# A change to a kernel

A Trainium2 kernel in raw Bass. Each change is traced through the code before it is run; then its result is given, and at the end why.

## The inputs

The reference program's inputs, by name, type and shape:

~~~text
L0_attn_x: float32 [8, 1024, 256]
L0_attn_W_in: float32 [256, 1024]
L0_attn_W_conv: float32 [512, 3]
L0_attn_W_x: float32 [512, 48]
L0_attn_W_dt: float32 [16, 512]
L0_attn_b_dt: float32 [512]
L0_attn_A_log: float32 [512, 16]
L0_attn_D_param: float32 [512]
L0_attn_W_out: float32 [512, 256]
L0_ffn_router_w: float32 [8, 256]
L0_ffn_wg: float32 [8, 256, 1024]
L0_ffn_wu: float32 [8, 256, 1024]
L0_ffn_wd: float32 [8, 1024, 256]
~~~

## The kernel

This version passes the check below. Parts that the changes do not touch are left out, as marked.

~~~python
from contextlib import ExitStack
import concourse.bass as bass
from concourse import mybir
F32 = mybir.dt.float32
F32R = mybir.dt.float32r
BF16 = mybir.dt.bfloat16
F16 = mybir.dt.float16
I32 = mybir.dt.int32
U32 = mybir.dt.uint32
U16 = mybir.dt.uint16
ACT = mybir.ActivationFunctionType
ALU = mybir.AluOpType
AX = mybir.AxisListType
P = 128
BATCH, SEQ, DM = 8, 1024, 256
TOK = BATCH * SEQ
DI, NST, RANK = 512, 16, 16
XD = RANK + 2 * NST
CL = 512
CHUNKS = TOK // CL
DT = DI // P
LT = CL // P
KD = DM // P
TILES = TOK // P
TG, TI = 4, TOK // P // 4
EPS = 1e-5
HIGH_BITS = -1 << 12
EXP_AND_LOG = "natural_log_exp_and_others"
NE, FF = 8, 1024
CAP = max(1, int(1.25 * TOK / NE))
LB = 2
N_TAPS = 3
GATE = [f"r{t}" for t in range(DT)]
FRONT = ["xd", "ud0", "ud1", "cT"] + [f"d{t}" for t in range(DT)]
RAW = [f"u{t}" for t in range(DT)]
# ... lines 36 to 45 stand in the diff
           "lg": (0, 57, 57, 61, 62)}
READ_AT = {"r0": 3, "r1": 5, "C0": 4, "C1": 11, "r2": 9, "r3": 14, "xd": 25, "cT": 27, "u0": 37, "d0": 29, "d1": 34,
           "d2": 37, "d3": 40, "u1": 45, "ud0": 48, "u2": 54, "xt0": 52, "xt1": 54, "ud1": 57, "u3": 63, "lg": 63}
BEFORE_TURN = ('C0', 'cT', 'd0', 'o1', 'r0', 'r3', 'u3', 'ud0', 'ud1')
O_BLOCKS = ((2, 3), (0, 1))
SLOTS = NST * DT
SUM_LATE_AT = 24
SEED_AT, ACC_READ_AT = (7, 9), (7, 9)
SILU_AT, EXP_AT, LN_AT, NORM_AT, GATE_AT = 19, (42, 46), (49, 50), (40, 44, 45, 47), {5: 1, 6: 0}
SMALL_AT, ADD_AT, DU_AT = 9, 15, 15
DBU = [n % 3 for n in range(NST - 1)] + [1]
DBU_BACK = [next(k for k in range(1, NST) if DBU[(n - k) % NST] == DBU[n]) for n in range(NST)]
CARRY_ORDER = [n - DBU_BACK[n] for n in range(3, NST)] + [(n - DBU_BACK[n]) % NST for n in range(3)]
CARRY_HELD = NST - 2
FIRST_DECAY_AT = 59
BG = 2
GROUPS = NST // BG
LEAD_FILLS = 12
LEAD_READS = 0
FIRST = [f"v{t}" for t in range(DT)]
FIRST_FILL_AT = {"v0": (0, 0, 0, 0, 0, 0, 2), "v1": (1, 0, 0, 0, 1, 2, 3), "v2": (0, 2, 2, 3, 3, 4, 5), "v3": (1, 5,
                 6, 6, 8, 8, 9), "r0": (0, 6, 11), "r1": (0, 11, 13), "r2": (1, 12, 14), "r3": (0, 16, 16), "xd":
                 (0, 20, 21, 22, 24), "u0": (1, 21, 22, 24, 27, 27, 28), "cT": (0, 28), "d0": (1, 32), "d1": (0,
                 32), "d2": (1, 33), "u1": (1, 38, 38, 40, 41, 42, 46), "d3": (0, 35), "ud0": (0, 46), "u2": (1, 46,
                 49, 50, 52, 52, 54), "ud1": (0, 51), "u3": (0, 55, 56, 59, 60, 61, 62)}
FIRST_READ_AT = {"r0": 12, "r1": 15, "r2": 16, "r3": 18, "xd": 27, "cT": 30, "u0": 31, "d0": 33, "d1": 35, "d2": 37,
                 "u1": 48, "d3": 39, "ud0": 51, "u2": 62, "ud1": 54, "u3": 63, "v0": 3, "v1": 4, "v2": 6, "v3": 13}
FIRST_SILU_AT, FIRST_EXP_AT, FIRST_LN_AT = 20, (42, 44), (47, 48)
class Stage:
    def __init__(self, c, parity, main, front, raw, close):
        self.c, self.parity, self.other = c, parity, 1 - parity
        self.main, self.front, self.raw, self.close = main, front, raw, close
        self.last = close and not main
        first = isinstance(c, int) and c == 0
        fill_at = {**FILL_AT, **FIRST_FILL_AT} if first else FILL_AT
        self.fill_at = dict(sorted(fill_at.items(), key=lambda x: x[1][1]))
        self.read_at = {**READ_AT, **FIRST_READ_AT} if first else READ_AT
        self.silu_at = FIRST_SILU_AT if first else SILU_AT
        self.exp_at, self.ln_at = (FIRST_EXP_AT, FIRST_LN_AT) if first else (EXP_AT, LN_AT)
        self.soft_order = sorted(self.exp_at + self.ln_at)
        self.fills = [n for n in self.fill_at if n in GATE and main or n in FRONT and front or n in RAW and raw
                      or n in (CLOSE_LAST if self.last else CLOSE) and close or n in FIRST]
    def base(self):
        first = LEAD_FILLS + len(FIRST) + len(GATE) + len(FRONT) + len(RAW)
        if not isinstance(self.c, int) or 1 <= self.c < CHUNKS - 1:
            return self.c * len(FILL_AT) + (first - len(FILL_AT))
        if self.c < 1:
            return LEAD_FILLS
        last = first + len(FILL_AT) * (CHUNKS - 2) - len(RAW)
        return last + (len(GATE) + len(CLOSE) if self.c == CHUNKS else 0)
    def nth_full(self, name):
        return self.base() + sorted(self.fills, key=lambda x: (self.fill_at[x][-1], x not in BEFORE_TURN)).index(name)
    def base_read(self):
        k = len(VECTOR_READ)
        if not isinstance(self.c, int):
            first = LEAD_READS + len(FIRST) + len(GATE) + len(FRONT) + len(RAW)
            return self.c * (len(FILL_AT) - k) + (first - len(FILL_AT) + k)
        return self.base() - (LEAD_FILLS - LEAD_READS) - max(0, self.c - 1) * k
    def nth_read(self, name):
        read = [x for x in self.fills if x not in VECTOR_READ]
        return self.base_read() + sorted(read, key=lambda x: self.read_at[x]).index(name)
    def wait_bank(self, pe, name, ring_read, rows_summed, scanned):
        same = [x for x in self.fills if self.fill_at[x][0] == self.fill_at[name][0]]
        k = same.index(name)
        if k and same[k - 1] in VECTOR_READ:
            pe.wait_ge(rows_summed, self.c * LT - (LB if same[k - 1] == "o0" else 0))
        else:
            wait_over(pe, ring_read, self.nth_read(same[k - 1]) + 1 if k else self.base_read())
        late = [x for x in same if self.fill_at[x][1] > EARLY_SLOT]
        if self.main and self.fill_at[name][0] == EARLY_BANK and late and name == late[0]:
            pe.wait_ge(scanned, self.c * SLOTS + EARLY_SLOT + 1)
    def early_bank_free(self):
        used = [x for x in self.fills if self.fill_at[x][0] == EARLY_BANK and x in self.read_at
                and self.read_at[x] <= EARLY_AT]
        return self.nth_read(max(used, key=lambda x: self.read_at[x])) + 1 if used else self.base_read()
    def da_bank_free(self, slot):
        return self.c * SLOTS + slot - (3 if slot == EARLY_SLOT + 2 else 1)
    def state_before(self, n, back):
        if n >= back:
            return (self.c * NST + (n - back), n - back, self.parity) if self.main else None
        before_ran = self.close
        return (self.c * NST + (n - back), n - back + NST, self.other) if before_ran else None
def over_chunks(eng, emit):
    emit(Stage(0, 0, True, True, True, False))
    for c in range(1, CHUNKS - 3):
        emit(Stage(c, c % 2, True, True, True, True))
    emit(Stage(CHUNKS - 3, 1, True, True, True, True))
    emit(Stage(CHUNKS - 2, 0, True, True, False, True))
    emit(Stage(CHUNKS - 1, 1, True, False, False, True))
    emit(Stage(CHUNKS, 0, False, False, False, True))
def wait_over(eng, semaphore, value):
    if not isinstance(value, int) or value > 0:
        eng.wait_ge(semaphore, value)
def attention(nc, a, dram, k, logits, ident):
    with ExitStack() as ctx:
# ... lines 141 to 168 left out
        yacc = [sb(f"yacc{i}", [P, LB, DI]) for i in range(2)]
# ... lines 170 to 197 left out
        acc_bank = [ctx.enter_context(nc.psum_tensor(f"acc{i}", [P, DT, P], F32)) for i in range(LB)]
# ... lines 199 to 220 left out
        ring_full = sem("ring_full")
        ring_read = sem("ring_read")
# ... lines 223 to 230 left out
        da_ready = sem("da_ready")
# ... lines 232 to 246 left out
        rows_measured = sem("rows_measured")
# ... lines 248 to 250 left out
        shift_ready = sem("shift_ready")
# ... lines 252 to 270 left out
        LEAD = ["e0", "e1", "e2", "e3", "xd", "ud0", "d0", "d1", "d2", "d3", "cT", "ud1"]
        acc_flat = [acc[:].rearrange("p t q -> p (t q)") for acc in acc_bank]
        lead_bank = {"e0": acc_flat[0], "e1": acc_flat[1], "e2": hd_bank, "e3": w2_bank, "xd": gen_bank[0],
                     "ud0": gen_bank[1], "d0": da_bank[0], "d1": da_bank[1], "d2": acc_flat[0], "d3": acc_flat[1],
                     "cT": hd_bank, "ud1": w2_bank}
# ... lines 276 to 282 left out
        def _(sp):
# ... lines 284 to 305 left out
            def chunk(s):
# ... lines 307 to 315 left out
                if s.main and s.front:
                    r3_full, next_column = value(s.nth_full("r3") + 1), value(c * HALF_PADDED + (HALF_PADDED + 1 + parity))
                if s.front:
                    xd_read = value(s.nth_read("xd") + 1)
                if s.close:
                    shifted = value(c)
                for g in range(GROUPS):
# ... lines 323 to 335 left out
                    if g == 6 and s.main:
                        if s.close:
                            sp.wait_ge(shift_ready, shifted)
# ... lines 339 to 352 left out
        def _(pool):
# ... lines 354 to 361 left out
            def chunk(s):
                c, parity, other = s.c, s.parity, s.other
                for n in range(NST):
                    if n in GATE_AT and s.close and not s.last:
                        half = GATE_AT[n]
                        if half == 1:
                            pool.wait_ge(gate_ready, c)
                            pool.wait_ge(acc_read, c * LB)
# ... lines 370 to 374 left out
                    if n == SMALL_AT and s.close and not s.last:
# ... lines 376 to 382 left out
                        nc.gpsimd.tensor_tensor(shift[:], minus_mean[:], rstd[:], ALU.mult).then_inc(shift_ready, 1)
# ... lines 384 to 429 left out
            def scale_last(h):
                rows = slice(O_BLOCKS[h][0], O_BLOCKS[h][0] + LB)
                before = CHUNKS - 1
                pool.wait_ge(moments_ready, before * LT + (h + 1) * LB)
# ... lines 434 to 440 left out
                nc.gpsimd.tensor_tensor(shift[:, rows], minus_mean[:, rows], rstd[:, rows], ALU.mult
                                        ).then_inc(shift_ready, 1)
# ... lines 443 to 446 left out
        def _(act):
# ... lines 448 to 466 left out
                for t in range(h * (DT // 2), (h + 1) * (DT // 2)):
                    act.wait_ge(lead_relu, t + 1)
                    nc.scalar.activation(tmp[:, t, :], lead_bank[f"d{t}"][:], ACT.Abs, bias=b_dt[:, t:t + 1]
                                         ).then_inc(lead_abs, 1)
                act.wait_ge(lead_abs, (h + 1) * (DT // 2))
                nc.scalar.activation(tmp[:, half, :], tmp[:, half, :], ACT.Exp, scale=-1.0).then_inc(soft_step, 1)
                act.wait_ge(soft_step, 2 * h + 1)
                nc.scalar.activation(tmp[:, half, :], tmp[:, half, :], ACT.Ln, bias=1.0).then_inc(soft_step, 1)
            act.wait_ge(ring_full, LEAD.index("ud1") + 1)
            nc.scalar.activation(yacc[0][:, 1, :], lead_bank["ud1"][:], ACT.Copy).then_inc(lead_evicted, 1)
            act.wait_ge(a_step, 2)
            def read_fill(s, name):
                c, other = s.c, s.other
                bank = gen_bank[s.fill_at[name][0]]
                act.wait_ge(ring_full, s.nth_full(name) + 1)
                what, j = name.rstrip("0123"), int(name[-1]) if name[-1].isdigit() else 0
                if what in ("u", "v"):
                    if j == 0:
                        act.wait_ge(u_ready, c + 2 if what == "u" else 1)
                    last = nc.scalar.activation(u_raw[:, j, :], bank[:], ACT.Copy)
                elif what == "r":
                    if j == 0:
                        act.wait_ge(delta_ready, c + 1)
                    last = nc.scalar.activation(tmp[:, j, :], bank[:], ACT.Copy)
                elif what == "xd":
                    act.wait_ge(b_stored, c * 16 + 16)
                    last = nc.scalar.activation(xdT[:], bank[0:XD, :], ACT.Copy)
                elif what == "ud":
                    last = nc.scalar.activation(yacc[other][:, j, :], bank[:], ACT.Copy)
                elif what == "cT":
                    if s.close:
                        act.wait_ge(summed, c * (NST * LB))
                        act.wait_ge(scaled, c * (NST * LB))
                    last = nc.scalar.activation(c_tok[other][:], bank[:, 0:LT * XD].rearrange(
                        "p (l n) -> p l n", l=LT), ACT.Copy)
                elif what == "d":
                    if j == 0:
                        act.wait_ge(gate_ready, c + 1)
                    nc.scalar.activation(tmp[:, j, :], bank[:], ACT.Abs, bias=b_dt[:, j:j + 1])
                    last = nc.scalar.activation(delta[other][:, j, :], bank[:], ACT.Relu, bias=b_dt[:, j:j + 1])
                elif what == "C":
                    last = nc.scalar.activation(yT[:, :, j * P:(j + 1) * P], bank[:].rearrange(
                        "p (t q) -> p t q", t=DT), ACT.Copy)
                elif what == "xt":
                    last = nc.scalar.activation(x1T[:, j, :], bank[:], ACT.Copy)
                else:
                    dst = logits[:, bass.ds((c - 1) * (LT * NE), LT * NE)]
                    last = nc.scalar.activation(dst, bank[:, 0:LT * NE], ACT.Copy)
                last.then_inc(ring_read, 1)
            def scale_state(state, i):
                index, n, parity = state
                act.wait_ge(w2_ready, index * LB + (i + 1))
                if not isinstance(index, int) or index >= 2:
                    act.wait_ge(acc_added, index * LB + (i - 3))
                nc.scalar.activation(hTC[(2 * n + i) % 4][:], w2_bank[:], ACT.Copy,
                                     scale=c_tok[parity][:, LB + i, RANK + NST + n:RANK + NST + n + 1]
                                     ).then_inc(scaled, 1)
            def chunk(s):
                c, parity, other = s.c, s.parity, s.other
                for slot in range(SLOTS):
                    n, t = slot // DT, slot % DT
                    if s.main:
                        if slot == 0:
                            act.wait_ge(delta_ready, c + 1)
                        if slot != EARLY_SLOT:
# ... lines 532 to 545 stand in the diff
                        nc.scalar.activation(yT[:, :, (LB + i) * P:(LB + i + 1) * P], acc_bank[i][:], ACT.Copy
                                             ).then_inc(acc_read, 1)
                    for name in s.fills:
                        if s.read_at.get(name) == slot:
                            read_fill(s, name)
                    if s.last and slot == READ_AT["C1"]:
                        act.wait_ge(top_shifted, 1)
                        nc.scalar.activation(tops["exps"], tops["shifted"], ACT.Exp).then_inc(top_exp, 1)
                    if slot == EARLY_AT and s.main:
                        en, et = EARLY_SLOT // DT, EARLY_SLOT % DT
                        wait_over(act, ring_read, s.early_bank_free())
                        nc.scalar.activation(gen_bank[EARLY_BANK][:], delta[parity][:, et, :], ACT.Exp,
                                             scale=a_neg[:, et, en:en + 1]).then_inc(da_ready, 1)
                    if slot == s.silu_at and s.main:
                        act.wait_ge(ring_read, s.nth_read("r3") + 1)
                        if s.front:
                            act.wait_ge(du_ready, c + 1)
                            act.wait_ge(seeded, c * LB + LB)
                            nc.scalar.activation(u[:], u_raw[:], ACT.Silu).then_inc(u_ready, 1)
                        wait_over(act, gated, c * 2)
                        nc.scalar.activation(gate[:], tmp[:], ACT.Silu).then_inc(gate_ready, 1)
                        nc.scalar.preload_act_table_set(EXP_AND_LOG)
                    if slot in s.exp_at and s.front:
                        h = s.exp_at.index(slot)
                        if h == 0:
                            act.wait_ge(ring_read, s.nth_read("d3") + 1)
                        half = slice(h * (DT // 2), (h + 1) * (DT // 2))
                        nc.scalar.activation(tmp[:, half, :], tmp[:, half, :], ACT.Exp, scale=-1.0
                                             ).then_inc(soft_step, 1)
                    if slot in s.ln_at and s.front:
                        h = s.ln_at.index(slot)
                        act.wait_ge(soft_step, c * 4 + (5 + s.soft_order.index(s.exp_at[h])))
                        half = slice(h * (DT // 2), (h + 1) * (DT // 2))
                        nc.scalar.activation(tmp[:, half, :], tmp[:, half, :], ACT.Ln, bias=1.0
                                             ).then_inc(soft_step, 1)
                    if slot == FIRST_DECAY_AT and s.front and parity == 0:
                        act.wait_ge(first_scaled, c // 2 + 1)
                        nc.scalar.activation(first_da[:], first_arg[:], ACT.Exp).then_inc(first_decay, 1)
                    if slot in NORM_AT and s.close and not s.last:
                        l = NORM_AT.index(slot)
                        if l == 0:
                            act.wait_ge(shift_ready, c)
                            wait_over(act, x1_stored, c * 32 - 32)
                        nc.scalar.activation(x1[:, l, :], resid[:, l, :], ACT.Identity, bias=shift[:, l:l + 1],
                                             scale=rstd[:, l:l + 1]).then_inc(x1_ready, 1)
            def close_last(h):
                first = O_BLOCKS[h][0]
                act.wait_ge(shift_ready, CHUNKS - 1 + h + 1)
                if h == 0:
                    act.wait_ge(x1_stored, (CHUNKS - 1) * 32)
                for l in O_BLOCKS[h]:
                    nc.scalar.activation(x1[:, l, :], resid[:, l, :], ACT.Identity, bias=shift[:, l:l + 1],
                                         scale=rstd[:, l:l + 1]).then_inc(x1_ready, 1)
                act.wait_ge(closing_turned, h + 1)
                nc.scalar.activation(x1T[:, :, first * P:(first + LB) * P], da_bank[h][:].rearrange(
                    "p (k q) -> p k q", k=KD), ACT.Copy).then_inc(closing_copied, 1)
            over_chunks(act, chunk)
            for h in range(len(O_BLOCKS)):
                close_last(h)
            act.wait_ge(closing_routed, 1)
            nc.scalar.activation(logits[:, (CHUNKS - 1) * LT * NE:CHUNKS * LT * NE], w2_bank[:, 0:LT * NE], ACT.Copy
                                 ).then_inc(ring_read, 1)
        @block.vector
        def _(dve):
            dve.wait_ge(consts_set, N_CONSTS)
# ... lines 611 to 617 left out
            nc.vector.tensor_tensor(k["earlier"][:], k["same_rows"][:], behind[:], ALU.mult).then_inc(table_step, 1)
# ... lines 619 to 639 left out
            dve.wait_ge(ring_full, LEAD.index("xd") + 1)
            nc.vector.tensor_copy(xdT[:], lead_bank["xd"][0:XD, :]).then_inc(lead_copied, 1)
# ... lines 642 to 645 left out
            dve.wait_ge(ring_full, LEAD.index("cT") + 1)
            nc.vector.tensor_copy(c_tok[0][:], lead_bank["cT"][:, 0:LT * XD].rearrange("p (l n) -> p l n", l=LT)
# ... lines 648 to 665 left out
            def add_state(s, state, l):
                index, n, parity = state
                dve.wait_ge(hd_ready, index * LB + (l + 1))
                if n == 0 and index == 0:
                    dve.wait_ge(lead_evicted, DT + 2)
                    dve.wait_ge(lead_copied, 2)
                elif n == 0:
                    dve.wait_ge(ring_read, s.base_read())
                else:
                    dve.wait_ge(summed, index * LB + (l - 1))
                nc.vector.scalar_tensor_tensor(
                    out=yacc[parity][:, l, :], in0=hd_bank[:],
                    scalar=c_tok[parity][:, l, RANK + NST + n:RANK + NST + n + 1],
                    in1=yacc[parity][:, l, :], op0=ALU.mult, op1=ALU.add).then_inc(summed, 1)
# ... lines 680 to 682 left out
                dve.wait_ge(ring_full, s.nth_full(name) + 1)
                wait_over(dve, x1_ready, c * LT - LT)
                for l in O_BLOCKS[int(name[1])]:
                    nc.vector.tensor_tensor(resid[:, l, :], gen_bank[s.fill_at[name][0]][:, l % 2 * DM:(l % 2 + 1) * DM],
                                            x_rows[:, l, :], ALU.add).then_inc(rows_summed, 1)
            def measure_rows(s, name):
                dve.wait_ge(rows_summed, s.c * LT - (LB if name == "o0" else 0))
                for l in O_BLOCKS[int(name[1])]:
                    nc.vector.bn_stats(stats[:, l, :], resid[:, l, :]).then_inc(rows_measured, 1)
            def aggregate_rows(s, name):
                for l in O_BLOCKS[int(name[1])]:
                    nc.vector.bn_aggr(mean_var[:, l, :], stats[:, l, :]).then_inc(moments_ready, 1)
            chain = [0]
            def link(*several):
                for ins in several:
                    chain[0] += 1
                    ins.then_inc(top_step, 1)
                dve.wait_ge(top_step, chain[0])
            def close_last(s):
                v, c = nc.vector, s.c
                scores = logits[:, 0:EARLY * NE].rearrange("p (t e) -> p t e", e=NE)
                dve.wait_ge(ring_read, Stage(CHUNKS - 1, 1, True, False, False, True).nth_read("lg") + 1)
                link(v.tensor_reduce(tops["row_max"], scores, AX.X, ALU.max))
                v.tensor_tensor(tops["shifted"], scores, tops["row_max"].to_broadcast([P, EARLY, NE]), ALU.subtract
                                ).then_inc(top_shifted, 1)
                dve.wait_ge(gate_ready, c)
                dve.wait_ge(acc_read, c * LB)
                late = slice(LB * P, LT * P)
                v.tensor_tensor(yT[:, :, late], yT[:, :, late], gate[:, :, late], ALU.mult).then_inc(gated, 1)
                dve.wait_ge(ring_read, s.nth_read("C1") + 1)
                early = slice(0, LB * P)
                v.tensor_tensor(yT[:, :, early], yT[:, :, early], gate[:, :, early], ALU.mult).then_inc(gated, 1)
                first_choice(v, link, tops, EARLY, k["first_wins"][:], scores)
                sum_rows(s, "o0")
                measure_rows(s, "o0")
                dve.wait_ge(rows_measured, c * LT - LB)
                dve.wait_ge(shift_ready, c - 1)
                aggregate_rows(s, "o0")
                dve.wait_ge(top_exp, 1)
                left_over(v, link, tops)
                sum_rows(s, "o1")
                measure_rows(s, "o1")
                dve.wait_ge(rows_measured, c * LT)
                aggregate_rows(s, "o1")
                second_choice(v, link, tops, EARLY, k["first_wins"][:])
                link(v.tensor_tensor(k["fw"][:, :, :, 0:TI - 1].rearrange("p g e i -> p i g e"),
                                     by_group(tops["equal"]), by_group(tops["key"]), ALU.add))
            def chunk(s):
                c, parity = s.c, s.parity
                for slot in range(SLOTS):
                    n, t = slot // DT, slot % DT
                    if s.main:
                        dve.wait_ge(da_ready, c * 64 + DA_ORDER.index(slot) + 1)
                        if t == 0:
                            if parity == 0:
                                dve.wait_ge(dbu_ready, c * NST + n + 1)
                            else:
                                dve.wait_ge(folded, (c - 1) // 2 * NST + n + 1)
                            done = n - DBU_BACK[n]
                            if done >= 0 or s.close:
                                dve.wait_ge(w2_ready, c * (NST * LB) + LB * done + LB)
                            if done >= 0 and parity == 0:
                                dve.wait_ge(carried, c * (NST // 2) + CARRY_ORDER.index(done) + 1)
                            if done < 0 and parity == 1:
                                dve.wait_ge(carried, c * (NST // 2) + (CARRY_ORDER.index(done + NST) + 1 - NST // 2))
# ... lines 748 to 766 stand in the diff
                        measure_rows(s, "o1")
                    if slot == SUM_LATE_AT + 1 and s.close and not s.last:
                        dve.wait_ge(rows_measured, c * LT)
                        aggregate_rows(s, "o1")
            over_chunks(dve, chunk)
            close_last(Stage(CHUNKS, 0, False, False, False, True))
        @block.tensor
        def _(pe):
            pe.wait_ge(xt_loaded, 16)
            pe.wait_ge(w_loaded, 16)
            for t in range(DT):
                for k in range(KD):
                    last = nc.tensor.matmul(lead_bank[f"e{t}"][:], w_staging[:, k, t * P:(t + 1) * P],
                                            xT[:, k, N_TAPS - 1:N_TAPS - 1 + CL], start=k == 0, stop=k == KD - 1)
                last.then_inc(ring_full, 1)
            pe.wait_ge(weights_in, N_WEIGHTS * 16)
            for t in range(DT):
                if t < DT - 1:
                    pe.wait_ge(lead_u, t + 1)
                else:
                    pe.wait_ge(u_ready, 1)
                last = nc.tensor.matmul(lead_bank["xd"][0:XD, :], w_x[:, t, :], u[:, t, :], start=t == 0, stop=t == DT - 1)
            last.then_inc(ring_full, 1)
            pe.wait_ge(diag_ready, DT)
            def lead_ud(j):
                for t in range(DT):
                    last = nc.tensor.matmul(lead_bank[f"ud{j}"][:, t * P:(t + 1) * P], u[:, t, j * P:(j + 1) * P],
                                            diag_d[:, t, :], start=True, stop=True)
                last.then_inc(ring_full, 1)
            lead_ud(0)
            pe.wait_ge(lead_copied, 1)
            for t in range(DT):
                nc.tensor.matmul(lead_bank[f"d{t}"][:], w_dt[:, t * P:(t + 1) * P], xdT[0:RANK, :], start=True, stop=True
                                 ).then_inc(ring_full, 1)
            for l in range(LT):
                last = nc.tensor.matmul(lead_bank["cT"][:, l * XD:(l + 1) * XD], xdT[:, l * P:(l + 1) * P],
                                        ident[0:XD, 0:XD], start=True, stop=True)
            last.then_inc(ring_full, 1)
            lead_ud(1)
            pe.wait_ge(late_in, N_LATE * 16)
            pe.wait_ge(taps_ready, N_TAPS)
            def fill(s, name, part):
                c, other = s.c, s.other
                bank = gen_bank[s.fill_at[name][0]]
                parts = len(s.fill_at[name]) - 1
                if part == 0:
                    s.wait_bank(pe, name, ring_read, rows_summed, scanned)
                what, j = name.rstrip("0123"), int(name[-1]) if name[-1].isdigit() else 0
                if what in ("u", "v"):
                    if j == 0 and part == 0:
                        pe.wait_ge(xt_loaded, c * 16 + 48 if what == "u" else 32)
                    if name == "v1" and part == 0:
                        pe.wait_ge(lead_evicted, DT + 1)
                    tap, k = part // KD, part % KD
                    last = nc.tensor.matmul(bank[:], w_u[:, tap, k, j * P:(j + 1) * P], xT[:, k, tap:tap + CL],
                                            start=part == 0, stop=part == parts - 1)
                elif what == "r":
                    if j == 0 and part == 0:
                        pe.wait_ge(xr_loaded, c * 16 + 16)
                    last = nc.tensor.matmul(bank[:], w_r[:, part, j * P:(j + 1) * P], xT_r[:, part, :], start=part == 0,
                                            stop=part == KD - 1)
                elif what == "xd":
                    if part == 0:
                        pe.wait_ge(u_ready, c + 2)
                    last = nc.tensor.matmul(bank[0:XD, :], w_x[:, part, :], u[:, part, :], start=part == 0,
                                            stop=part == DT - 1)
                elif what == "cT":
                    pe.wait_ge(ring_read, s.nth_read("xd") + 1)
# ... lines 835 to 841 left out
                        last = nc.tensor.matmul(bank[:, t * P:(t + 1) * P], u[:, t, j * P:(j + 1) * P],
                                                diag_d[:, t, :], start=True, stop=True)
                elif what == "C":
                    pe.wait_ge(summed, c * (NST * LB) + (j - 1))
                    for t in range(DT):
                        last = nc.tensor.transpose(bank[:, t * P:(t + 1) * P], yacc[other][:, j, t * P:(t + 1) * P],
                                                   ident[:])
                elif what == "o":
                    if part == 0:
                        pe.wait_ge(gated, c * 2 + (j - 1))
                    for l, t in [(l, t) for l in O_BLOCKS[j] for t in range(DT)][2 * part:2 * part + 2]:
                        last = nc.tensor.matmul(bank[:, l % 2 * DM:(l % 2 + 1) * DM], yT[:, t, l * P:(l + 1) * P],
                                                w_out[:, t, :], start=t == 0, stop=t == DT - 1)
                elif what == "xt":
                    if j == 0:
                        pe.wait_ge(x1_ready, c * LT)
                    for l in range(LT):
                        last = nc.tensor.transpose(bank[:, l * P:(l + 1) * P], x1[:, l, j * P:(j + 1) * P], ident[:])
                else:
                    if part == 0:
                        pe.wait_ge(ring_read, s.nth_read("xt1") + 1)
                    for k in range(KD):
                        last = nc.tensor.matmul(bank[:, part * NE:(part + 1) * NE], x1T[:, k, part * P:(part + 1) * P],
                                                w_rt[:, k, :], start=k == 0, stop=k == KD - 1)
                if part == parts - 1:
                    last.then_inc(ring_full, 1)
            def turn(state, l):
                index, n, _ = state
                if l < LB:
                    wait_over(pe, summed, index * LB + l)
                    bank, done = hd_bank, hd_ready
                else:
                    wait_over(pe, scaled, index * LB + (l - LB))
                    bank, done = w2_bank, w2_ready
                for t in range(DT):
                    last = nc.tensor.transpose(bank[:, t * P:(t + 1) * P], hst[DBU[n]][:, t, l * P:(l + 1) * P],
                                               ident[:])
                last.then_inc(done, 1)
            def accumulate(state, i):
                index, n, _ = state
                pe.wait_ge(scaled, index * LB + (i + 1))
                for t in range(DT):
                    last = nc.tensor.matmul(acc_bank[i][:, t, :], hTC[(2 * n + i) % 4][:, t * P:(t + 1) * P], ident[:],
                                            start=False, stop=n == NST - 1, is_transpose=True, skip_group_check=True)
                last.then_inc(acc_added, 1)
            def seed(s, i):
                c = s.c
                pe.wait_ge(u_ready, c + 1)
                if s.close:
                    pe.wait_ge(acc_read, c * LB + (i - 1))
                for t in range(DT):
                    last = nc.tensor.matmul(acc_bank[i][:, t, :], diag_d[:, t, :], u[:, t, (LB + i) * P:(LB + i + 1) * P],
                                            start=t == 0, stop=False, skip_group_check=True)
                last.then_inc(seeded, 1)
            def chunk(s):
                c = s.c
                for slot in range(SLOTS):
                    n, q = slot // DT, slot % DT
                    one, two = s.state_before(n, 1), s.state_before(n, 2)
                    for name in s.fills:
                        if name in BEFORE_TURN:
                            for part in [k for k, at in enumerate(s.fill_at[name][1:]) if at == slot]:
                                fill(s, name, part)
                    if slot == DT and c == 0:
                        pe.wait_ge(lead_evicted, DT + 2)
                        pe.wait_ge(lead_copied, 2)
# ... lines 908 to 914 stand in the diff
                        seed(s, SEED_AT.index(slot))
                    for name in s.fills:
                        if name not in BEFORE_TURN:
                            for part in [k for k, at in enumerate(s.fill_at[name][1:]) if at == slot]:
                                fill(s, name, part)
            def close_last(h):
                first = O_BLOCKS[h][0]
                pe.wait_ge(x1_ready, (CHUNKS - 1) * LT + (h + 1) * LB)
                for kk in range(KD):
                    for i in range(LB):
                        last = nc.tensor.transpose(da_bank[h][:, (kk * LB + i) * P:(kk * LB + i + 1) * P],
                                                   x1[:, first + i, kk * P:(kk + 1) * P], ident[:])
                last.then_inc(closing_turned, 1)
                pe.wait_ge(closing_copied, h + 1)
                for l in O_BLOCKS[h]:
                    for kk in range(KD):
                        last = nc.tensor.matmul(w2_bank[:, l * NE:(l + 1) * NE], x1T[:, kk, l * P:(l + 1) * P],
                                                w_rt[:, kk, :], start=kk == 0, stop=kk == KD - 1)
                if h == len(O_BLOCKS) - 1:
                    last.then_inc(closing_routed, 1)
            over_chunks(pe, chunk)
            for h in range(len(O_BLOCKS)):
                close_last(h)
def make_ident(nc, ident):
    with nc.semaphore("ident_step") as ident_step, nc.Block() as block:
        @block.gpsimd
        def _(pool):
            nc.gpsimd.memset(ident[:], 0.0).then_inc(ident_step, 1)
            pool.wait_ge(ident_step, 1)
            nc.gpsimd.affine_select(out=ident[:], in_=ident[:], compare_op=ALU.not_equal, fill=1.0, base=0,
                                    pattern=[[-1, P]], channel_multiplier=1).then_inc(ident_step, 1)
            pool.wait_ge(ident_step, 2)
ST = CAP // P
SJ = 2
JT = ST // SJ
CHUNK = ((0, 4), (4, 3), (7, 3))
UNITS = (2, 4, 5)
JC = len(CHUNK)
FT_ = FF // P
NS = JC * FT_
WIDE = 4 * P
LAG, HS = 3, 6
PIECE = 2 * KD * P
PIECES = FT_ + FT_ // 2
NV = 5
QT = TILES // 8
PREPARE_AT = {1: (0, 1), 2: (2, 3), 3: (4, 5), 5: (6, 7), 6: (8, 9), 7: (10, 11), 9: (12, 13)}
LIST_AT = {6: (0, 1), 7: (2, 3), 8: (4, 5), 10: (6, 7)}
READ_LIST_AT = 11
TURN_AT = {16: 0, 17: 1, 18: 2}
LATE_TURN_AT = {1: 3, 2: 4}
FIRST_TURN_AT = {1: 2, 2: 3, 3: 4}
EVICT_AT = {LAG + FT_ * (j + 1): j for j in range(JC - 1)}
EVICT_LAST_AT = LAG - 1
G = 4
NG = TILES // G
ROW_BUFFERS = 14
IN_LIST, FREE_ROWS = 5, 2
ON_ACT = [3] * NG
FIRST_NORM_AT, NORM_LAG = 5, 4
MEASURE_OWN_AT = {15: 0, 22: 1}
OWN_NORM_AT = 21
LAST = NE - 1
def weight_buffers(nc, ctx):
    def sb(name, shape, dt=F32):
        return ctx.enter_context(nc.sbuf_tensor(name, shape, dt))
# ... lines 981 to 1039 left out
def route(nc, a, k, w, logits, ident):
    with ExitStack() as ctx:
# ... lines 1042 to 1047 left out
        tops.update({name: sb(f"last_{name}", [P, LT, 1])[:] for name in TOP_THIN})
        same_expert, same_rows = k["same_expert"], k["same_rows"]
        minus_half_same, earlier = k["minus_half_same"], k["earlier"]
# ... lines 1051 to 1070 left out
        slot = sb("slot", [P, 4 * P], U16)
        bank = ctx.enter_context(nc.psum_tensor("flip", [P, 4 * P], F32))
        total = ctx.enter_context(nc.psum_tensor("total", [P, 3], F32))
        before = [ctx.enter_context(nc.psum_tensor(f"before{i}", [P, 1], F32)) for i in range(2)]
# ... lines 1075 to 1178 left out
        def _(dve):
# ... lines 1180 to 1263 left out
            link(v.tensor_scalar(slot[:], bank[:], float(P - 1), None, ALU.add))
            def flat(t):
                return t[:].rearrange("p g e i -> p (g e i)")
            mark(v.tensor_scalar(flat(k["low"]), slot[:], P - 1, None, ALU.bitwise_and))
            link(v.tensor_scalar(flat(k["high"]), slot[:], 7, None, ALU.logical_shift_right))
def experts(nc, a, k, w, dram, ident, out):
    with ExitStack() as ctx:
# ... lines 1271 to 1360 left out
        shift_ready = sem("shift_ready2")
# ... lines 1362 to 1412 left out
        def _(pool):
# ... lines 1414 to 1443 left out
            def root(k):
# ... lines 1445 to 1453 left out
                nc.gpsimd.tensor_tensor(pair_shift[k][:], pair_minus_mean[k][:], pair_rstd[k][:], ALU.mult
                                        ).then_inc(shift_ready, 1)
                normalise(2 * k)
                normalise(2 * k + 1)
            def normalise(i):
                pool.wait_ge(shift_ready, i // 2 + 1)
# ... lines 1460 to 1708 left out
        def _(act):
# ... lines 1710 to 1738 left out
            def normalise(i):
                act.wait_ge(shift_ready, i // 2 + 1)
# ... lines 1741 to 1792 left out
        def _(pe):
# ... lines 1794 to 1807 left out
            def turn(e, u):
                pe.wait_ge(gathered[u], (e + 1) * (SJ * 16))
                if u == 0:
                    pe.wait_ge(token_ready, e + 1)
                if u >= 2:
                    pe.wait_ge(tr_read, e * JT + u - 1)
                for kk in range(KD):
                    for s in range(SJ):
                        last = nc.tensor.transpose(tr_bank[u % 2][:, kk, s * P:(s + 1) * P],
                                                   xg[:, u * SJ + s, kk * P:(kk + 1) * P], ident[:])
                last.then_inc(tr_full, 1)
# ... lines 1819 to 1851 left out
            def expert(e, par, kind):
                if kind == "start":
                    make_list(0, range(8), True)
                    for u in range(UNITS[0]):
                        turn(0, u)
                    return
                late = FIRST_TURN_AT if kind == "mid0" else LATE_TURN_AT
                for n in range(NS):
# ... lines 1860 to 1862 left out
                    if n in late:
                        turn(e, late[n])
# ... lines 1865 to 1870 left out
                    if n in TURN_AT:
                        turn(e + 1, TURN_AT[n])
# ... lines 1873 to 1876 left out
def build(nc, a, out):
    with ExitStack() as ctx:
# ... lines 1879 to 1890 left out
        k.update({
# ... lines 1892 to 1925 left out
~~~

## The check

Each version is built for the chip and then run in the instruction-level simulator with its race detector on. The run must end, and the outputs must be finite and agree with the reference within bounds. A version can fail by a data race, a semaphore race, a deadlock, NaN or inf, wrong values, a read of memory that it has not written, or a refusal by the build. The simulator fills memory that was never written with NaN and refuses most reads of bytes that still belong to an earlier tile.

## Change 1, to the kernel above

~~~diff
--- before.py
+++ after.py
@@ -36,10 +36,15 @@
 CLOSE = ["C0", "C1", "o0", "o1", "xt0", "xt1", "lg"]
 CLOSE_LAST = CLOSE[:4]
 VECTOR_READ = ("o0", "o1")
-EARLY_SLOT, EARLY_AT, EARLY_BANK, EARLY_STATE = 20, 16, 1, 4
+EARLY_SLOT, EARLY_AT, EARLY_BANK, EARLY_STATE = 20, 15, 1, 4
+SUM_AT = {4 * n + 2 * l + 1: (n, l) for n in range(16) for l in range(2) if n != EARLY_STATE + 1}
+SUM_AT.update({17: SUM_AT.pop(15), 18: SUM_AT[17]})
+TURN_ORDER = {n: ((0,), (2,), (1,), (3,)) for n in range(16)}
+TURN_ORDER[EARLY_STATE] = ((2,), (), (0,), (3, 1))
+TURN_ORDER[EARLY_STATE + 1] = ((0,), (1,), (2,), (3,))
 DA_ORDER = sorted(range(64), key=lambda slot: EARLY_AT + 0.5 if slot == EARLY_SLOT else slot)
 FILL_AT = {"r0": (0, 0, 1), "r1": (1, 1, 4), "C0": (0, 3), "r2": (0, 6, 7), "C1": (1, 8), "r3": (1, 11, 11),
-           "o0": (0, 14, 16, 17, 18), "o1": (1, 21, 21, 22, 23), "xd": (0, 21, 23, 23, 23), "cT": (0, 26),
+           "o0": (0, 15, 16, 17, 18), "o1": (1, 21, 22, 23, 23), "xd": (0, 21, 23, 23, 23), "cT": (0, 26),
            "u0": (1, 27, 29, 30, 31, 33, 34), "d0": (0, 28), "d1": (0, 30), "d2": (0, 35),
            "u1": (1, 37, 39, 40, 40, 41, 43), "d3": (0, 37), "u2": (1, 45, 45, 46, 50, 50, 50), "ud0": (0, 46),
            "xt0": (0, 49), "xt1": (0, 52), "u3": (1, 54, 56, 57, 59, 60, 61), "ud1": (0, 55),
@@ -532,14 +537,14 @@
                             wait_over(act, scanned, s.da_bank_free(slot))
                             nc.scalar.activation(da_bank[t % 2][:], delta[parity][:, t, :], ACT.Exp,
                                                  scale=a_neg[:, t, n:n + 1]).then_inc(da_ready, 1)
-                    if t == 3 and s.state_before(n, 1) is not None:
+                    if t == (0 if n == EARLY_STATE else 1) and s.state_before(n, 2) is not None:
+                        scale_state(s.state_before(n, 2), 1)
+                    if t == (2 if n == EARLY_STATE else 3) and s.state_before(n, 1) is not None:
                         if n == 1 and c == 0:
                             act.wait_ge(lead_copied, 2)
                         elif n == 1:
                             act.wait_ge(ring_read, s.base_read())
                         scale_state(s.state_before(n, 1), 0)
-                    if t == 1 and s.state_before(n, 2) is not None:
-                        scale_state(s.state_before(n, 2), 1)
                     if slot in ACC_READ_AT and s.close:
                         i = ACC_READ_AT.index(slot)
                         act.wait_ge(acc_added, c * (NST * LB) + (i - 1))
@@ -748,19 +753,19 @@
                         decay = gen_bank[EARLY_BANK] if slot == EARLY_SLOT else da_bank[t % 2]
                         nc.vector.tensor_tensor_scan(hst[DBU[n]][:, t, :], decay[:], dbu[DBU[n]][:, t, :],
                                                      0.0, ALU.mult, ALU.add).then_inc(scanned, 1)
-                    if t % 2 == 1 and n != EARLY_STATE + 1 and s.state_before(n, 1) is not None:
-                        add_state(s, s.state_before(n, 1), t // 2)
+                    if slot in SUM_AT and s.state_before(SUM_AT[slot][0], 1) is not None:
+                        add_state(s, s.state_before(SUM_AT[slot][0], 1), SUM_AT[slot][1])
                     if slot == EARLY_SLOT:
                         if s.main:
                             add_state(s, s.state_before(n, 1), 0)
                         if s.close and not s.last:
                             sum_rows(s, "o0")
                             measure_rows(s, "o0")
-                            dve.wait_ge(rows_measured, c * LT - LB)
-                            wait_over(dve, shift_ready, c - 1)
                         if s.main:
                             add_state(s, s.state_before(n, 1), 1)
                         if s.close and not s.last:
+                            dve.wait_ge(rows_measured, c * LT - LB)
+                            wait_over(dve, shift_ready, c - 1)
                             aggregate_rows(s, "o0")
                     if slot == SUM_LATE_AT and s.close and not s.last:
                         sum_rows(s, "o1")
@@ -908,7 +913,8 @@
                     if q == 0 and one is not None:
                         pe.wait_ge(scanned, one[0] * DT + DT)
                     if one is not None:
-                        turn(one, ((0, 1, 2, 3) if n == EARLY_STATE + 1 else (0, 2, 1, 3))[q])
+                        for l in TURN_ORDER[n][q]:
+                            turn(one, l)
                     if q % 2 == 1 and two is not None:
                         accumulate(two, q // 2)
                     if slot in SEED_AT and s.main:
~~~

### Trace

1. Hunks in order.
- Constants: `EARLY_AT` goes from 16 to 15. `SUM_AT` and `TURN_ORDER` tables are new. In `FILL_AT`, `o0` (bank 0) starts at slot 15 and `o1` (bank 1) has parts at 21, 22, 23, 23. `FIRST_FILL_AT` and `FIRST_READ_AT` are not in the diff.
- ACT: `scale_state` of the state two back moves to t=0 when n=4, and that of the state one back to t=2 when n=4. Touches w2_bank, hTC, `scaled`.
- DVE: `add_state` is driven by `SUM_AT`, and the waits on `rows_measured` and `shift_ready` move below the second add of slot 20. Touches hd_bank, yacc, `summed`.
- PE: turns follow `TURN_ORDER`. Touches hd_bank, w2_bank, `hd_ready`, `w2_ready`.

2. The `SUM_AT` table. The base gives slot 4n+2l+1, with slots 21 and 23 absent. The update evaluates its dict before applying it: `SUM_AT.pop(15)` is (3,1), and `SUM_AT[17]` is still (4,0). So 17 holds (3,1), 18 holds (4,0) and 19 holds (4,1). DVE then sums state 2 l=1 at slot 17, state 3 l=0 at 18, state 3 l=1 at 19, and state 4 twice at 20. Order and total are unchanged: 32 adds per chunk.

3. Do the hd turns still meet the adds, for c=0? State 2 l=1 is turned at slot 14 (hd_ready 6) and added at DVE slot 17, giving summed 6. Turn of state 3 l=0 at PE slot 18 waits summed>=6. DVE slot 18 waits hd_ready>=7, given by that turn. Turn l=1 at PE slot 19 waits summed>=7, given at DVE 18. DVE 19 gives 8. State 4 l=0 at PE slot 20 waits summed>=8. No cycle, and hd_bank is never overwritten before its add.

4. The w2 side. PE slot 16 turns state 3 l=2 after `wait_over(pe, scaled, index * LB + 0)`, which is scaled>=6. The sixth is state 2 i=1 at ACT slot 16, which waits w2_ready>=6 (PE slot 15) and acc_added>=2 (state 0, done in n=2). ACT slot 18 scales state 3 i=0 on w2_ready>=7 and acc_added>=3 (slot 13). PE slot 19 turn l=3 needs scaled>=7. ACT slot 21 takes w2_ready>=8. Values follow one another without a cycle.

5. For n=4 the order is `((2,), (), (0,), (3, 1))`, so l=1 reads hst after l=3 has raised `w2_ready`. Can the scan of n=6 overwrite hst[0] (DBU[3]=DBU[6]=0) on w2_ready alone, while turn l=1 still reads? DVE waits hd_ready>=8 in `add_state` at slot 19, before the scan of slot 24. That orders the read first on DVE, so this closes.

6. The DVE waits at slot 20: `rows_measured` and `shift_ready` still precede `aggregate_rows(s, "o0")`, the only thing there that uses stats and overwrites mean_var. The bn_stats pair still increments after the same row sums. Closes.

7. `o0` at slot 15, steady chunk. It is in bank 0, after C1's predecessors: bank-0 fills before it are r0, C0 and r2, and `wait_bank` waits for r2's read (slot 9). It needs `gated` c*2+1, from the Pool half whose order is unchanged. `o1` keeps its first slot 21, so the late test `fill_at[x][1] > EARLY_SLOT` still picks it and waits `scanned` past slot 20.

8. `EARLY_AT` = 15, steady chunk. The early Exp writes `gen_bank[1]` after `wait_over(act, ring_read, s.early_bank_free())`. Bank 1 has r1 (read 5), C1 (read 11) and r3 (read 14). All have read_at <= 15; the maximum is r3, so the wait covers its read. The next fill of the bank, o1, waits for the early scan. `DA_ORDER` places slot 20 at 15.5, matching ACT, where the Exp of slot 15 precedes the early one. Steady chunks close.

9. `EARLY_AT` = 15, chunk 0. Here `fill_at` and `read_at` are overridden. Bank 1 has v1 (read 4), v3 (last part 9, read 13) and `"r2": (1, 12, 14)` with `"r2": 16` in `FIRST_READ_AT`. r0, r1, r3 and xd are in bank 0, v0 and v2 too. `early_bank_free` keeps only fills with `self.read_at[x] <= EARLY_AT`. At 16 this included r2, and ACT's loop read r2 in slot 16 ahead of the early Exp. At 15, r2 is excluded and the maximum is v3.

10. The numbers: base_read for c=0 is 12-(12-0)-0 = 0. Reads in order are v0 3, v1 4, v2 6, r0 12, v3 13, r1 15, r2 16. `early_bank_free` gives 4+1 = 5, where it gave 7 before. So ACT in slot 15 waits ring_read>=5 and writes all of `gen_bank[1]`. PE writes the same bank with r2's two groups of matmuls at slots 12 and 14, having waited only for v3's read, also 5.

11. Could another wait on ACT cover r2's matmuls before the early Exp? ACT slot 15 reads r1, waiting ring_full for r1. By last part, r1 (13) completes ahead of r2 (14), so it does not cover r2. `scale_state(state 2, 0)` at slot 15 waits for turn l=2, issued at PE slot 13. The decay Exp waits `scanned` for an earlier scan; DVE's adds by slot 13 wait for turn l=0 at slot 12. The turn of slot 14 has its add at DVE slot 17. None reaches r2's last matmul, which PE issues in slot 14 after that turn. In the other direction, PE waits for nothing from the early Exp: `wait_bank` adds the `scanned` wait only for the first late fill of bank 1, u0 at slot 21.

12. So PE's last write of r2 and ACT's write to `gen_bank[1]` have no order between them. The Trainium skill's PSUM page says TensorE and ScalarE in one bank and quadrant at once collide, and that nothing arbitrates. Even run one after the other, the data is lost: r2 over the decay spoils the scan of slot 20, while the decay over r2 is copied into tmp at slot 16 as gate input. The conflict is in chunk 0, which always runs.

13. Weighing: the table changes for turns, adds and scales close by their semaphore counts. The chunk-0 override of r2 breaks the assumption behind `EARLY_AT` = 15, giving an unordered pair of PSUM writes on every run. The wrong values it causes would come later than the race detector's report. The forecast is a data race on `gen_bank[1]`.

Verdict before the run: it fails with a data race (chance of passing: 3 in 100).

### Result

The version failed with a data race.

~~~text
PsumBankConflict: PSUM bank conflict (core 0): Activation WRITE(gen1) and the earlier PE WRITE(gen1) both use PSUM bank 7, partitions 0-31, and nothing orders them: the earlier instruction is PE instruction #122 and engine Activation is only synchronized with PE instructions through #117.
Prior Instruction I-11605 :  PE Matmult out=[dt.float32@gen1_set:[[512, 128], [1, 512]]] in=[dt.float32@xT_r_set+512:[[1024, 128], [1, 512]], dt.float32@w_r_set+768:[[1024, 128], [1, 128]]] start_tensor_calc=False stop_tensor_calc=True tile_size=(128, 128) tile_position=(0, 0)  update:S[ring_full]++1
Current Instruction I-2010 : ACT Activation wait:S[ring_read]>=5 out=[dt.float32@gen1_set:[[512, 128], [1, 512]]] in=[dt.float32@delta0_set:[[2048, 128], [1, 512]], 0, dt.float32@a_neg_set+5:[[64, 128], [1, 1]], 0] func=ActivationFunctionType.Exp  update:S[da_ready]++1
~~~

## Trying a fix

Steps 9 to 12 found this. Activation's `ring_read`>=5 is `nth_read("v3")` + 1, while PE #122, writing `gen1`, is r2's closing matmul; synchronization through #117 stops short of it. `EARLY_AT` = 15 with `"r2": 16` drops r2 from `early_bank_free`; reading r2 in slot 15 restores 7.

~~~diff
--- before.py
+++ after.py
@@ -74,5 +74,5 @@
                  32), "d2": (1, 33), "u1": (1, 38, 38, 40, 41, 42, 46), "d3": (0, 35), "ud0": (0, 46), "u2": (1, 46,
                  49, 50, 52, 52, 54), "ud1": (0, 51), "u3": (0, 55, 56, 59, 60, 61, 62)}
-FIRST_READ_AT = {"r0": 12, "r1": 15, "r2": 16, "r3": 18, "xd": 27, "cT": 30, "u0": 31, "d0": 33, "d1": 35, "d2": 37,
+FIRST_READ_AT = {"r0": 12, "r1": 15, "r2": 15, "r3": 18, "xd": 27, "cT": 30, "u0": 31, "d0": 33, "d1": 35, "d2": 37,
                  "u1": 48, "d3": 39, "ud0": 51, "u2": 62, "ud1": 54, "u3": 63, "v0": 3, "v1": 4, "v2": 6, "v3": 13}
 FIRST_SILU_AT, FIRST_EXP_AT, FIRST_LN_AT = 20, (42, 44), (47, 48)
~~~

The slot 15 reads precede the early Exp, and its wait becomes `ring_read`>=7, after r2's matmuls and copy. r1 and r2 tie, but the stable sort and the read loop both follow `s.fills`, r1 first, so counts hold. ACT now waits for PE slot 14, whose turn needs only the DVE add of slot 13; no cycle appears. Left-out Pool code could still hold a fault from the reordered turns, a modest risk. Chance of passing: 91 in 100.

The patched version passed the check.

The patched version passed, which bears out the restored order in chunk 0 in the simulator; it was not run on a chip. The patch cures the fault: the wait for `ring_read` again counts r2's copy. It puts r2's copy ahead of the early Exp again, in chunk 0 only, and keeps the rest of the change. The run did not test the change's hunks one by one, and the printed steady tables need no such mend.

## Why change 1 failed

Before ACT borrows a bank that PE fills, every earlier fill of it and that fill's read must be known complete to ACT; the rule is from the code and the message. Before the change, `EARLY_AT` 16 equalled r2's read slot in chunk 0, and ACT's loop reads its fills before the early Exp. A chip is exposed too (not run): without overlap, the decay or r2 can still be overwritten before it is read.

The trace in hindsight. The trace reached the real cause. Steps 9 and 10 decided it, and step 11 found no other cover.

Step 7 is false where it says "It needs `gated` c*2+1". The code has `c * 2 + (j - 1)`, which for o0 with j = 0 is c*2-1. Step 10 is false where it speaks of "r2's two groups of matmuls": each part of r2 is one matmul, and the two form one accumulation group, started at slot 12 and closed at slot 14. The 32 adds of step 2 are those of a steady chunk; chunk 0 has no state before n = 0 and makes 30. The finding does not depend on any of these. Step 7's "Pool half whose order is unchanged" leans partly on left-out Pool lines.

The patched version keeps the new turn and sum tables and the moved `scale_state` calls, so its pass supports what steps 2 to 6 conclude, in the simulator only. No second fault showed.

To carry over. When a constant such as `EARLY_AT` is compared with per-slot read tables to choose a wait, re-evaluate the choice with the overriding first-chunk tables as well as the steady ones. Check that every earlier fill of the borrowed bank is still covered.
